# A change to a kernel

A Trainium2 kernel in raw Bass. Each change is traced through the code before it is run; then its result is given, and at the end why.

## The inputs

From the reference program:

~~~python
kernel_name = 'mk_decoder_preln_d1_seqx_r4_18d151'
~~~

The reference program's inputs, by name, type and shape:

~~~text
x: float32 [2, 512, 256]
ctx_512: float32 [2, 1024, 128]
L0_attn_Wq: float32 [256, 256]
L0_attn_Wkv: float32 [128, 256]
L0_attn_Wproj: float32 [256, 256]
L0_xattn_Wq: float32 [256, 1024]
L0_xattn_Wk: float32 [128, 1024]
L0_xattn_Wv: float32 [128, 1024]
L0_xattn_Wo: float32 [1024, 256]
L0_xattn_bo: float32 [256]
L0_ffn_gate_weight: float32 [32, 256]
L0_ffn_e_score_correction_bias: float32 [32]
L0_ffn_experts_gate_up: float32 [32, 256, 256]
L0_ffn_experts_down: float32 [32, 256, 128]
L0_ffn_shared_gate_w: float32 [256, 256]
L0_ffn_shared_up_w: float32 [256, 256]
L0_ffn_shared_down_w: float32 [256, 256]
~~~

## The kernel

This version passes the check below. Parts that the changes do not touch are left out, as marked.

~~~python
from contextlib import ExitStack
import numpy as np
import concourse.bass as bass
from concourse import mybir
ACT = mybir.ActivationFunctionType
ALU = mybir.AluOpType
AX = mybir.AxisListType
F32 = mybir.dt.float32
F32R = mybir.dt.float32r
BF16 = mybir.dt.bfloat16
P = 128
B, T, C = 2, 512, 256
TILES = T // P
NT = B * TILES
KC = C // P
EPS_LN = 1e-5
EPS_NORM = 1e-6
NH, NKV, HD = 16, 4, 16
REP = NH // NKV
QKH = NH + NKV
QKC = QKH * HD
QKV = QKC + NKV * HD
SCALE_A = HD ** -0.5
VW = HD + 1
OSTEP = 32
XH, XD, M, CD = 16, 64, 1024, 128
SCALE_X = XD ** -0.5
PAIRS = XH // 2
UNITS_X = B * PAIRS
QB = T // P
KB = M // P
QKV_X = (KC + 2) * P
WPAIR = QKV_X + C
JOBS = 5
NE, NI, GROUPS, TOP_GROUPS, TOP_K, ROUTE_SCALE, SHARED = 32, 128, 8, 4, 6, 2.5, 2
GS = NE // GROUPS
EXPERTS = NE + SHARED
WEXP = KC * 2 * NI + C
PARTS = 3
NONE, TAKEN = -1e30, 1e30
def mk_decoder(nc, ins, out):
    ctx = ExitStack()
    stage_a = ExitStack()
    with ctx:
        def sb(name, shape, dt, stack=ctx):
            return stack.enter_context(nc.sbuf_tensor(name, shape, dt))
        def sem(name):
            return ctx.enter_context(nc.semaphore(name))
        banks = ctx.enter_context(nc.psum_tensor("banks", [P, 8, 512], F32))
        ident = sb("ident", [P, P], F32)
# ... lines 51 to 63 left out
        def sa(name, shape, dt):
            return sb(name, shape, dt, stage_a)
# ... lines 66 to 71 left out
        cosv = sa("cosv", [P, TILES, HD], F32)
        sinv = sa("sinv", [P, TILES, HD], F32)
        mask = sa("mask", [P, 2, P], F32)
        xh = sa("xh", [P, KC, T], F32R)
        xl = sa("xl", [P, KC, T], F32R)
        qkv = sa("qkv", [P, TILES, QKV], F32)
        sq = sa("sq", [P, TILES, QKC], F32)
        ss = sa("ss", [P, TILES * QKH], F32)
        s0 = sa("s0", [P, TILES * QKH], F32)
        s1 = sa("s1", [P, TILES * QKH], F32)
        rn = sa("rn", [P, TILES * QKH], F32)
        qn = sa("qn", [P, TILES, QKH, HD], F32)
        ra = sa("ra", [P, TILES, QKH, HD], F32)
        rb = sa("rb", [P, TILES, QKH, HD], F32)
        hl = sa("hl", [P, TILES * QKH, 4, HD], F32R)
        qT = sa("qT", [64, NH, T], F32R)
        kT = sa("kT", [64, NKV, T], F32R)
        va = sa("va", [P, TILES, NKV, VW], F32)
        E = sa("E", [P, 2, 2, REP, P], F32)
        y = sa("y", [P, 2, C], F32)
        ri = sa("ri", [P, NH], F32)
        yh = sa("yh", [P, KC, P], F32R)
        yl = sa("yl", [P, KC, P], F32R)
        ctxT = sa("ctxT", [P, B * M], F32)
        stage_a.close()
        stage_b = ExitStack()
        def sx(name, shape, dt):
            return sb(name, shape, dt, stage_b)
# ... lines 100 to 126 left out
        def sf(name, shape, dt):
            return sb(name, shape, dt, stage_f)
# ... lines 129 to 162 left out
        YF_BANK, G_BANK, C_BANK, U_BANK = 0, 4, 6, 7
        S_BANK, PT_BANK, O_BANK, MISC = 0, 4, 6, 7
        Y_BANK, R_BANK = 0, 4
# ... lines 166 to 246 left out
        ones_ok = sem("ones_ok")
# ... lines 248 to 252 left out
        dve_step = sem("dve_step")
# ... lines 254 to 259 left out
        sq_ok = sem("sq_ok")
# ... lines 261 to 266 left out
        kswap_ok = sem("kswap_ok")
        qkT_ps = sem("qkT_ps")
        even_ok = sem("even_ok")
        odd_ok = sem("odd_ok")
        s_ps = sem("s_ps")
        exp_ok = sem("exp_ok")
        mcur_ok = sem("mcur_ok")
        mprev_ok = sem("mprev_ok")
        pv_done = sem("pv_done")
        y_ok = sem("y_ok")
        yT_ps = sem("yT_ps")
        yh_ok = sem("yh_ok")
        yl_ok = sem("yl_ok")
        proj_ps = sem("proj_ps")
        x1_ok = sem("x1_ok")
        out_done = sem("out_done")
        UNITS = TILES * NKV
        def prev_masks(n):
            return max(0, n - NKV)
        block = ctx.enter_context(nc.Block())
        @block.sync
        def _(sp):
            sp.dma_start(x_sb[:], ins["x"].rearrange("b (t p) c -> p (b t) c", p=P)).then_inc(x_in, 16)
            sp.dma_start(wqkv[:], ins["wqkv"].rearrange("(k p) n -> p k n", p=P)).then_inc(wa_in, 16)
            sp.dma_start(wp[:], ins["wp"].rearrange("(k p) n -> p k n", p=P)).then_inc(wa_in, 16)
            sp.dma_start(cosv[:], ins["cosv"].rearrange("(t p) d -> p t d", p=P)).then_inc(const_in, 16)
            sp.dma_start(sinv[:], ins["sinv"].rearrange("(t p) d -> p t d", p=P)).then_inc(const_in, 16)
            sp.dma_start(mask[:], ins["mask"]).then_inc(const_in, 16)
            sp.sem_inc(o_free, 1)
            sp.sem_inc(o_sum, 2)
            sp.sem_inc(y_used, 2)
            sp.sem_inc(nTl2_ok, 2)
            sp.sem_inc(nTl3_ok, 2)
            sp.dma_start(ctxT[:], ins["ctxT"]).then_inc(ctx_in, 16)
            def load_pair(pair):
                sp.dma_start(wraw[:, bass.ds(pair % 2, 1), :].rearrange("p o n -> p (o n)"),
                             ins["wx"][bass.ds(pair, 1)].rearrange("o p n -> p (o n)")).then_inc(wx_in, 16)
            sp.dma_start(wraw[:, 0], ins["wx"][0]).then_inc(wx_in, 16)
            sp.wait_ge(wx_in, 16)
            sp.dma_start(wraw[:, 1], ins["wx"][1]).then_inc(wx_in, 16)
            sp.wait_ge(x1_ok, NT)
            sp.dma_start(bo2[:], ins["bo2"]).then_inc(bo_in, 16)
            with sp.Fori(0, PAIRS - 2) as p:
                sp.wait_ge(wx_used, p + 1)
                sp.wait_ge(wx_in, p * 16 + 32)
                load_pair(p + 2)
            sp.wait_ge(x2_ok, B)
            sp.dma_start(wg[:], ins["wg"].rearrange("(k p) e -> p k e", p=P)).then_inc(gate_in, 16)
            sp.dma_start(ebias[:], ins["ebias"].partition_broadcast(P)).then_inc(gate_in, 16)
            sp.dma_start(sel[:], ins["sel"]).then_inc(gate_in, 16)
            for j in range(2):
                sp.dma_start(wf_raw[:, j], ins["wf"][j]).then_inc(wf_in[j], 16)
            with sp.Fori(1, EXPERTS // 2) as i:
                for j in range(2):
                    sp.wait_ge(wf_ok, i * 2 + j - 1)
                    sp.dma_start(wf_raw[:, j], ins["wf"][bass.ds(i * 2 + j, 1)].rearrange("o p n -> p (o n)"))\
                        .then_inc(wf_in[j], 16)
            o_v = out.rearrange("b (t p) c -> p (b t) c", p=P)
            for r in range(NT // 2):
                sp.wait_ge(y_fin, r + 1)
                sp.dma_start(o_v[:, 2 * r:2 * r + 2], y_out[:, 2 * r:2 * r + 2]).then_inc(out_done, 16)
            sp.wait_ge(out_done, 16 * (NT // 2))
        @block.gpsimd
        def _(pool):
            pool.memset(ident[:], 0.0).then_inc(ident_ok, 1)
            pool.wait_ge(ident_ok, 1)
            pool.affine_select(out=ident[:], in_=ident[:], compare_op=ALU.not_equal, fill=1.0, base=0,
                               pattern=[[-1, P]], channel_multiplier=1).then_inc(ident_ok, 1)
            pool.memset(va[:, :, :, HD:VW], 1.0).then_inc(ones_ok, 1)
            pool.wait_ge(wa_in, 32)
            pool.tensor_copy(wqkv_h[:], wqkv[:]).then_inc(wa_hi, 1)
            pool.tensor_copy(wp_h[:], wp[:]).then_inc(wa_hi, 1)
            pool.wait_ge(wa_hi, 2)
            pool.tensor_tensor(wqkv_l[:], wqkv[:], wqkv_h[:].bitcast(F32), ALU.subtract).then_inc(wa_ok, 1)
            pool.tensor_tensor(wp_l[:], wp[:], wp_h[:].bitcast(F32), ALU.subtract).then_inc(wa_ok, 1)
            pool.wait_ge(ctx_in, 16)
            pool.tensor_copy(ctx_h[:], ctxT[:]).then_inc(ctx_hi, 1)
            pool.wait_ge(ctx_hi, 1)
            pool.tensor_tensor(ctx_l[:], ctxT[:], ctx_h[:].bitcast(F32), ALU.subtract).then_inc(ctx_ok, 1)
            pool.wait_ge(const_in, 48)
            with pool.Fori(0, B) as b:
                pool.wait_ge(qn_ok, b + 1)
                for half in range(2):
                    lo, hi = (0, HD // 2) if half == 0 else (HD // 2, HD)
                    src = slice(HD // 2, HD) if half == 0 else slice(0, HD // 2)
                    pool.tensor_tensor(
                        rb[:, :, :, lo:hi], qn[:, :, :, src],
                        sinv[:, :, lo:hi].unsqueeze(2).broadcast_to([P, TILES, QKH, HD // 2]),
                        ALU.mult).then_inc(rope_b, 1)
                for n in range(UNITS):
                    pool.wait_ge(exp_ok, b * UNITS + n + 1)
                    pool.tensor_tensor(E[:, n % 2, 1], E[:, n % 2, 1],
                                       mask[:, 1, :].unsqueeze(1).broadcast_to([P, REP, P]),
                                       ALU.mult).then_inc(mcur_ok, 1)
            pool.wait_ge(x1_ok, NT)
            pool.memset(ones1[:], 1.0).then_inc(ones_ok, 1)
            psteps = [0]
            def split(h_out, l_out, raw, base, ready, waits):
                for s_, v_ in waits:
                    pool.wait_ge(s_, v_)
                pool.sem_inc(pool_go, 1)
                psteps[0] += 1
                pool.tensor_copy(h_out, raw).then_inc(pool_step, 1)
                pool.wait_ge(pool_step, base + psteps[0])
                pool.sem_inc(pool_go, 1)
                pool.tensor_tensor(l_out, raw, h_out.bitcast(F32), ALU.subtract).then_inc(*ready)
            def raw_w(pair, lo, hi):
                slot = bass.ds(pair % 2, 1) if not isinstance(pair, int) else slice(pair % 2, pair % 2 + 1)
                return wraw[:, slot, lo:hi].rearrange("p o n -> p (o n)")
            QK = (KC + 1) * P
            def split_wqk(pair, base, waits):
                split(wx_h[:, 0:QK], wx_l[:, 0:QK], raw_w(pair, 0, QK), base, (wqk_ok, 1), waits)
            def split_wv(pair, base, waits):
                split(wx_h[:, QK:], wx_l[:, QK:], raw_w(pair, QK, QKV_X), base, (wv_ok, 1), waits)
            def split_wo(pair, base):
                slot = bass.ds(pair, 1) if not isinstance(pair, int) else slice(pair, pair + 1)
                wh, wl = (w[:, slot, :].rearrange("p o n -> p (o n)") for w in (wo_h, wo_l))
                split(wh, wl, raw_w(pair, QKV_X, WPAIR), base, (wo_ok, 1), [])
                pool.wait_ge(wo_ok, pair + 1)
                pool.sem_inc(wx_used, 1)
            def double_q(unit, b):
                pool.wait_ge(qlo_ok, unit + 1)
                pool.sem_inc(pool_go, 1)
                pool.tensor_copy(q_ll[0:64, b, 1], q_ll[64:P, b, 1].bitcast(F32)).then_inc(q_low, 1)
                pool.wait_ge(q_low, unit + 1)
                pool.sem_inc(pool_go, 1)
                pool.tensor_copy(q_ll[64:P, b, 0], q_ll[0:64, b, 0].bitcast(F32)).then_inc(q_ok, 1)
                pool.wait_ge(q_ok, unit + 1)
            def split_v(unit, b, a, base):
                half = v_hl[:, b, 4 * a:4 * a + 4]
                split(half[:, :, :, 0], half[:, :, :, 1], v_raw[:, a].rearrange("p (k h d) -> p k h d", k=4, h=2), base,
                      (v_ok, 1), [(misc_out, unit * JOBS + 4 + a)])
                if a == 1:
                    pool.wait_ge(v_ok, unit * 2 + 2)
# ... lines 401 to 416 left out
            PER_PAIR = 7
# ... lines 418 to 443 left out
            with pool.Fori(0, PAIRS) as i:
                for b in range(B):
                    pool.wait_ge(onh_ok, i * 2 + b + 1)
                    pool.tensor_tensor(on_l[:, b], on[:, b], on_h[:, b].bitcast(F32), ALU.subtract).then_inc(onl_ok, 1)
            pool.wait_ge(x2_ok, B)
            pool.memset(identb[:], 0.0).then_inc(f_const, 1)
# ... lines 450 to 455 left out
            pool.wait_ge(wg_hi, 1)
            pool.tensor_tensor(wg_l[:], wg[:], wg_h[:].bitcast(F32), ALU.subtract).then_inc(wg_ok, 1)
            def split_expert(j, e):
                pool.tensor_copy(wf_h[:, j], wf_raw[:, j]).then_inc(wf_step, 1)
                pool.wait_ge(wf_step, e + 1)
                pool.tensor_tensor(wf_l[:, j], wf_raw[:, j], wf_h[:, j].bitcast(F32), ALU.subtract).then_inc(wf_ok, 1)
            for e in range(2):
                pool.wait_ge(wf_in[e], 16)
# ... lines 464 to 468 left out
                    pool.wait_ge(d_ps, i * 4 + 2 * j - 2)
                    pool.sem_inc(pool_go, 1)
                    split_expert(j, e)
        @block.scalar
        def _(act):
            def copy_yh(act, b, t):
                act.wait_ge(yT_ps, b * TILES + t + 1)
                act.activation(yh[:], banks[:, 2, 0:C].rearrange("p (k n) -> p k n", k=KC), ACT.Copy).then_inc(yh_ok, 1)
            act.wait_ge(var_ok, 1)
            act.activation(sd[:], ve[:], ACT.Sqrt).then_inc(sqrt_ok, 1)
            with act.Fori(0, B) as b:
                def copy_xh(t):
                    act.wait_ge(xT_ps, b * TILES + t + 1)
                    act.activation(xh[:, :, t * P:(t + 1) * P],
                                   banks[:, t % 2, 0:C].rearrange("p (k n) -> p k n", k=KC),
                                   ACT.Copy).then_inc(xh_ok, 1)
                def copy_qkv(t):
                    act.wait_ge(qkv_ps, b * TILES + t + 1)
                    act.activation(qkv[:, t, :], banks[:, 2 + t % 2, 0:QKV], ACT.Copy).then_inc(qkv_ok, 1)
                copy_xh(0)
                copy_xh(1)
                copy_qkv(0)
                copy_xh(2)
                copy_qkv(1)
                copy_xh(3)
                copy_qkv(2)
                copy_qkv(3)
                act.wait_ge(qkv_ok, (b + 1) * TILES)
                act.activation(sq[:], qkv[:, :, 0:QKC], ACT.Square).then_inc(sq_ok, 1)
                act.wait_ge(ones_ok, 1)
                act.activation(va[:, :, :, 0:HD], qkv[:, :, QKC:QKV].rearrange("p t (g d) -> p t g d", g=NKV),
                               ACT.Copy).then_inc(sq_ok, 1)
                act.wait_ge(ss_ok, b + 1)
                act.activation(s0[:], ss[:], ACT.Sqrt).then_inc(s0_ok, 1)
                act.wait_ge(r_ok, b + 1)
                act.activation(hl[:, :, 0:2, :], ra[:].rearrange("p t h d -> p (t h) d").unsqueeze(2)
                               .broadcast_to([P, TILES * QKH, 2, HD]), ACT.Copy).then_inc(hi_ok, 1)
                act.wait_ge(hl_ok, b + 1)
                kr = hl[:].rearrange("p (t h) c d -> p t h c d", t=TILES)[:, :, NH:QKH]
                act.activation(kr[:, :, :, 1, :], kr[:, :, :, 3, :].bitcast(F32), ACT.Copy).then_inc(kswap_ok, 1)
                act.activation(kr[:, :, :, 2, :], kr[:, :, :, 0, :].bitcast(F32), ACT.Copy).then_inc(kswap_ok, 1)
                for t in range(TILES):
                    act.wait_ge(qkT_ps, b * TILES + t + 1)
# ... lines 512 to 514 left out
                    act.activation(kT[:, 0:NKV:2, t * P:(t + 1) * P],
                                   banks[0:64, t % 2, 0:C].rearrange("p (h n) -> p h n", n=P),
                                   ACT.Copy).then_inc(even_ok, 1)
                for n in range(UNITS):
                    t, g = n // NKV, n % NKV
                    act.wait_ge(s_ps, b * UNITS + n + 1)
                    if n >= 2:
                        act.wait_ge(pv_done, b * UNITS + n - 1)
                    k0 = 0 if t else 1
                    r = 4 + 2 * (n % 2)
                    act.activation(E[:, n % 2, k0:2], banks[:, r + k0:r + 2, :].rearrange("p a (h n) -> p a h n", n=P),
                                   ACT.Exp, scale=SCALE_A).then_inc(exp_ok, 1)
                    if g == 1 and t >= 1:
                        copy_yh(act, b, t - 1)
                copy_yh(act, b, TILES - 1)
            act.wait_ge(var2_ok, 1)
            act.activation(sd[:], ve[:], ACT.Sqrt).then_inc(sqrt2_ok, 1)
            def turn_out(i, ps, ok):
                for j in range(2):
                    act.wait_ge(ps, i * 2 + j + 1)
                    act.activation(nT_h[:, :, bass.ds((i * 2 + j) * P, P)],
                                   banks[:, j, 0:C].rearrange("p (k n) -> p k n", k=KC), ACT.Copy).then_inc(ok, 1)
            with act.Fori(0, NT // 2) as i:
                turn_out(i, nT2_ps, nTh2_ok)
            def high_q(unit, b):
                act.wait_ge(misc_ps, unit * JOBS + 1)
                for h in range(2):
                    for rows in (slice(64 * h, 64 * h + 64), slice(64 - 64 * h, P - 64 * h)):
                        act.activation(q_hh[rows, b, h], banks[64 * h:64 * h + 64, MISC], ACT.Copy, scale=SCALE_X)\
                            .then_inc(mh_ok, 1)
            def high_k(unit, b, c):
                act.wait_ge(misc_ps, unit * JOBS + 2 + c)
                for h in range(2):
                    rows = slice(64 * h, 64 * h + 64)
                    act.activation(k_st[rows, b, h, c * 512:c * 512 + 512], banks[rows, MISC], ACT.Copy)\
                        .then_inc(mh_ok, 1)
            def copy_v(unit, a):
                act.wait_ge(misc_ps, unit * JOBS + 4 + a)
                if not (isinstance(unit, int) and unit == 0):
                    act.wait_ge(v_ok, unit * 2 - 1 + a)
                act.activation(v_raw[:, a], banks[:, MISC], ACT.Copy).then_inc(misc_out, 1)
            def exp_x(head, h, q):
                act.wait_ge(max_ok, head * QB + q + 1)
                act.activation(probs[:, h, q], banks[:, S_BANK + 2 * (q % 2):S_BANK + 2 * (q % 2) + 2]
                               .rearrange("p a n -> p (a n)"), ACT.Exp, bias=nmax[:, h * QB + q:h * QB + q + 1],
                               accum_out=sums[:, bass.ds(head * QB + q, 1)]).then_inc(ex_ok, 1)
            def high_p(head, kb):
                act.wait_ge(pT_ps, head * KB + kb + 1)
                act.activation(pT_h[:, kb % 4], banks[:, PT_BANK + kb % 2], ACT.Copy).then_inc(pTh_ok, 1)
            def copy_o(head, h, unit):
                act.wait_ge(o_ps, head + 1)
                rows = slice(64 * h, 64 * h + 64)
                act.activation(o_all[rows, bass.ds(unit, 1), :].rearrange("p o n -> p (o n)"), banks[0:64, O_BANK], ACT.Copy)
                act.wait_ge(o_sum, head + 1)
                act.activation(o_low[rows], banks[64:P, O_BANK], ACT.Copy).then_inc(o_free, 1)
            def half(unit, b, h, jobs, scored):
                head = unit * 2 + h
                for kb in range(KB):
                    high_p(head, kb)
                    if jobs and h == 0 and kb in (1, 3, 5):
                        if kb == 1:
                            high_q(unit + 1, 1 - b)
                        else:
                            high_k(unit + 1, 1 - b, kb // 2 - 1)
                    if jobs and h == 1 and kb in (1, 3):
                        copy_v(unit + 1, kb // 2)
                    if kb % 2 == 1 and scored:
                        exp_x(head + 1, 1 - h, kb // 2)
                copy_o(head, h, unit)
# ... lines 584 to 598 left out
            def spread_sums(unit, b):
                act.activation(rexp[:, b].rearrange("p q (h d) -> p q h d", h=2),
                               rsum[:, bass.ds(unit, 1)].rearrange("p o h q -> p q (o h)").unsqueeze(3)
                               .broadcast_to([P, QB, 2, XD]), ACT.Copy).then_inc(rexp_ok, 1)
# ... lines 603 to 626 left out
            def silu(n, c):
                act.wait_ge(g_ps, n + 1)
                act.activation(sg[:, c], banks[:, G_BANK + c], ACT.Silu).then_inc(sg_ok, 1)
            def high_h(n, c):
                act.wait_ge(hid_ok, n + 1)
                act.activation(hid_h[:, c], hid[:, c], ACT.Copy).then_inc(hh_ok, 1)
# ... lines 633 to 643 left out
            for r in range(2):
                act.activation(yT[:, r], banks[:, YF_BANK + r], ACT.Copy).then_inc(yT_a, 1)
        @block.vector
        def _(dve):
            def add_x1(dve, b, t):
                dve.wait_ge(proj_ps, b * TILES + t + 1)
                xt = x_sb[:, bass.ds(b * TILES + t, 1), :].rearrange("p o c -> p (o c)")
                dve.tensor_tensor(xt, banks[:, 3, 0:C], xt, ALU.add).then_inc(x1_ok, 1)
            steps = [0]
            def step(ins_, base=0):
                steps[0] += 1
                ins_.then_inc(dve_step, 1)
                dve.wait_ge(dve_step, base + steps[0])
# ... lines 657 to 662 left out
            step(last)
            dve.tensor_scalar(ve[:], mv[:, :, 1], EPS_LN, None, ALU.add).then_inc(var_ok, 1)
            dve.wait_ge(sqrt_ok, 1)
            step(dve.reciprocal(sr[:], sd[:]))
            step(dve.tensor_tensor(sr[:], sr[:], ve[:], ALU.mult))
            step(dve.tensor_tensor(sd[:], sd[:], sr[:], ALU.add))
            step(dve.tensor_scalar(sd[:], sd[:], 0.5, None, ALU.mult))
            step(dve.reciprocal(rstd[:], sd[:]))
            first = steps[0]
            PER_BATCH = 13
            with dve.Fori(0, B) as b:
                steps[0] = 0
                base = b * PER_BATCH + first
                def norm_x(t):
                    dve.tensor_scalar(xn[:, t % 2], x_sb[:, bass.ds(b * TILES + t, 1), :].rearrange("p o c -> p (o c)"),
                                      mv[:, bass.ds(b * TILES + t, 1), 0], rstd[:, bass.ds(b * TILES + t, 1)],
                                      ALU.subtract, ALU.mult).then_inc(xn_ok, 1)
                def low_x(t):
                    dve.wait_ge(xh_ok, b * TILES + t + 1)
                    dve.tensor_tensor(xl[:, :, t * P:(t + 1) * P],
                                      banks[:, t % 2, 0:C].rearrange("p (k n) -> p k n", k=KC),
                                      xh[:, :, t * P:(t + 1) * P].bitcast(F32), ALU.subtract).then_inc(xl_ok, 1)
                norm_x(0)
                norm_x(1)
                low_x(0)
                norm_x(2)
                low_x(1)
                norm_x(3)
                low_x(2)
                low_x(3)
                dve.wait_ge(sq_ok, 2 * b + 1)
                dve.tensor_reduce(ss[:], sq[:].rearrange("p t (h d) -> p (t h) d", d=HD), AX.X, ALU.add)\
                    .then_inc(ss_ok, 1)
                dve.wait_ge(s0_ok, b + 1)
                step(dve.tensor_scalar(s1[:], s0[:], 1e-30, None, ALU.max), base)
                step(dve.reciprocal(s1[:], s1[:]), base)
                step(dve.tensor_tensor(s1[:], s1[:], ss[:], ALU.mult), base)
                step(dve.tensor_tensor(s1[:], s1[:], s0[:], ALU.add), base)
                step(dve.tensor_scalar(s1[:], s1[:], 0.5, EPS_NORM, ALU.mult, ALU.add), base)
                step(dve.reciprocal(rn[:], s1[:]), base)
                dve.tensor_tensor(qn[:], qkv[:, :, 0:QKC].rearrange("p t (h d) -> p t h d", d=HD),
                                  rn[:].rearrange("p (t h) -> p t h", t=TILES).unsqueeze(3)
                                  .broadcast_to([P, TILES, QKH, HD]), ALU.mult).then_inc(qn_ok, 1)
                dve.wait_ge(qn_ok, b + 1)
                dve.wait_ge(const_in, 48)
                step(dve.tensor_tensor(ra[:], qn[:], cosv[:].unsqueeze(2).broadcast_to([P, TILES, QKH, HD]),
                                       ALU.mult), base)
                dve.wait_ge(rope_b, 2 * b + 2)
                dve.tensor_tensor(ra[:], ra[:], rb[:], ALU.add).then_inc(r_ok, 1)
                dve.wait_ge(hi_ok, b + 1)
                dve.wait_ge(r_ok, b + 1)
                dve.tensor_tensor(hl[:, :, 2:4, :], ra[:].rearrange("p t h d -> p (t h) d").unsqueeze(2)
                                  .broadcast_to([P, TILES * QKH, 2, HD]),
                                  hl[:, :, 0:2, :].bitcast(F32), ALU.subtract).then_inc(hl_ok, 1)
                for t in range(TILES):
                    dve.wait_ge(qkT_ps, b * TILES + t + 1)
                    dve.tensor_copy(qT[:, 1:NH:2, t * P:(t + 1) * P],
                                    banks[64:128, 4 + 2 * (t % 2):6 + 2 * (t % 2), :]
                                    .rearrange("p a (h n) -> p (a h) n", n=P))
                    dve.tensor_copy(kT[:, 1:NKV:2, t * P:(t + 1) * P],
                                    banks[64:128, t % 2, 0:C].rearrange("p (h n) -> p h n", n=P)).then_inc(odd_ok, 1)
                for n in range(UNITS):
                    t, g = n // NKV, n % NKV
                    if t:
                        dve.wait_ge(exp_ok, b * UNITS + n + 1)
                        dve.tensor_tensor(E[:, n % 2, 0], E[:, n % 2, 0],
                                          mask[:, 0, :].unsqueeze(1).broadcast_to([P, REP, P]),
                                          ALU.mult).then_inc(mprev_ok, 1)
                    if g == 1 and t >= 1:
                        dve.wait_ge(yh_ok, b * TILES + t)
                        dve.tensor_tensor(yl[:], banks[:, 2, 0:C].rearrange("p (k n) -> p k n", k=KC),
                                          yh[:].bitcast(F32), ALU.subtract).then_inc(yl_ok, 1)
                    if g == 2 and t >= 1:
                        add_x1(dve, b, t - 1)
                    if g == NKV - 1:
                        dve.wait_ge(pv_done, b * UNITS + n + 1)
                        o = banks[:, t % 2, :].rearrange("p (h w) -> p h w", w=OSTEP)
                        step(dve.reciprocal(ri[:], o[:, :, HD]), base)
                        dve.tensor_tensor(y[:, t % 2].rearrange("p (h d) -> p h d", d=HD), o[:, :, 0:HD],
                                          ri[:].unsqueeze(2).broadcast_to([P, NH, HD]), ALU.mult).then_inc(y_ok, 1)
                dve.wait_ge(yh_ok, (b + 1) * TILES)
                dve.tensor_tensor(yl[:], banks[:, 2, 0:C].rearrange("p (k n) -> p k n", k=KC),
                                  yh[:].bitcast(F32), ALU.subtract).then_inc(yl_ok, 1)
                add_x1(dve, b, TILES - 1)
                step(dve.memset(ri[:], 0.0), base)
                step(dve.memset(ri[:], 0.0), base)
                assert steps[0] == PER_BATCH, steps
            def spread(done, var_sem, sqrt_sem, base):
                for s_, v_ in done:
                    dve.wait_ge(s_, v_)
                for t in range(NT):
                    last = dve.bn_stats(stats[:, t, :], x_sb[:, t, :])
                step(last, base)
                for t in range(NT):
                    last = dve.bn_aggr(mv[:, t, :], stats[:, t, :])
                step(last, base)
                dve.tensor_scalar(ve[:], mv[:, :, 1], EPS_LN, None, ALU.add).then_inc(var_sem, 1)
                dve.wait_ge(sqrt_sem, 1)
                step(dve.reciprocal(sr[:], sd[:]), base)
                step(dve.tensor_tensor(sr[:], sr[:], ve[:], ALU.mult), base)
                step(dve.tensor_tensor(sd[:], sd[:], sr[:], ALU.add), base)
                step(dve.tensor_scalar(sd[:], sd[:], 0.5, None, ALU.mult), base)
                step(dve.reciprocal(rstd[:], sd[:]), base)
            def norm_turn(i, ok, hi, lo):
                for j in range(2):
                    tt = i * 2 + j
                    dve.tensor_scalar(xn[:, j], x_sb[:, bass.ds(tt, 1), :].rearrange("p o c -> p (o c)"),
                                      mv[:, bass.ds(tt, 1), 0], rstd[:, bass.ds(tt, 1)],
                                      ALU.subtract, ALU.mult).then_inc(ok, 1)
                for j in range(2):
                    tt = i * 2 + j
# ... lines 774 to 798 left out
            def max_x(head, h, q):
                dve.wait_ge(sx_ps, head * QB + q + 1)
                dve.tensor_reduce(nmax[:, h * QB + q:h * QB + q + 1],
                                  banks[:, S_BANK + 2 * (q % 2):S_BANK + 2 * (q % 2) + 2]
                                  .rearrange("p a n -> p (a n)"), AX.X, ALU.max, negate=True).then_inc(max_ok, 1)
            def low_p(head, kb):
                dve.wait_ge(pTh_ok, head * KB + kb + 1)
                dve.tensor_tensor(pT_l[:, kb % 4], banks[:, PT_BANK + kb % 2], pT_h[:, kb % 4].bitcast(F32),
                                  ALU.subtract).then_inc(pTl_ok, 1)
            def half(unit, b, h, jobs, scored, begun):
                head = unit * 2 + h
                for kb in range(KB):
                    if kb in (2, 4, 6) and scored:
                        max_x(head + 1, 1 - h, kb // 2)
                    low_p(head, kb)
                    if jobs and h == 0 and kb in (1, 3, 5):
                        if kb == 1:
                            low_q(unit + 1, 1 - b)
                        else:
                            low_k(unit + 1, 1 - b, kb // 2 - 1)
                if begun:
                    max_x(head + 2, h, 0)
# ... lines 821 to 892 left out
            def weigh_gate(n, c):
                dve.wait_ge(sg_ok, n + 1)
                dve.wait_ge(c_ps, n + 1)
                dve.tensor_tensor(gc[:, c], banks[:, C_BANK], sg[:, c], ALU.mult).then_inc(gc_ok, 1)
            def hidden(n, c):
                dve.wait_ge(u_ps, n + 1)
                dve.wait_ge(gc_ok, n + 1)
                dve.tensor_tensor(hid[:, c], banks[:, U_BANK], gc[:, c], ALU.mult).then_inc(hid_ok, 1)
                dve.wait_ge(hh_ok, n + 1)
                dve.tensor_tensor(hid_l[:, c], hid[:, c], hid_h[:, c].bitcast(F32), ALU.subtract).then_inc(hlo_ok, 1)
# ... lines 903 to 914 left out
        def _(pe):
            pe.wait_ge(ident_ok, 2)
            with pe.Fori(0, B) as b:
                def turn_x(t):
                    pe.wait_ge(xn_ok, b * TILES + t + 1)
                    for k in range(KC):
                        mm = pe.transpose(banks[:, t % 2, k * P:(k + 1) * P], xn[:, t % 2, k * P:(k + 1) * P], ident[:])
                    mm.then_inc(xT_ps, 1)
                def project_qkv(t):
                    pe.wait_ge(xl_ok, b * TILES + t + 1)
                    if t >= 2:
                        pe.wait_ge(qkv_ok, b * TILES + t - 1)
                    three_products(pe, banks[:, 2 + t % 2, 0:QKV],
                                   [(xh[:, k, t * P:(t + 1) * P], xl[:, k, t * P:(t + 1) * P],
                                     wqkv_h[:, k, :], wqkv_l[:, k, :]) for k in range(KC)]).then_inc(qkv_ps, 1)
# ... lines 930 to 957 left out
                def scores(n):
                    t, g = n // NKV, n % NKV
                    for j, kt in ((0, t - 1), (1, t)):
                        if kt >= 0:
                            mm = pe.matmul(banks[:, 4 + 2 * (n % 2) + j, :], kT[:, g, kt * P:(kt + 1) * P],
                                           qT[:, REP * g:REP * (g + 1), t * P:(t + 1) * P], start=True, stop=True)
                    mm.then_inc(s_ps, 1)
                def weigh(n):
                    t, g = n // NKV, n % NKV
                    pe.wait_ge(mcur_ok, b * UNITS + n + 1)
                    if t:
                        pe.wait_ge(mprev_ok, b * (UNITS - NKV) + prev_masks(n) + 1)
                    for r in range(REP):
                        h = REP * g + r
                        for j, kt in ((0, t - 1), (1, t)):
                            if kt >= 0:
                                mm = pe.matmul(banks[:, t % 2, h * OSTEP:h * OSTEP + VW], E[:, n % 2, j, r, :],
                                               va[:, kt, g, :], start=(j == 0 or t == 0), stop=(j == 1))
                    mm.then_inc(pv_done, 1)
                def turn_y(t):
                    pe.wait_ge(y_ok, b * TILES + t + 1)
                    for k in range(KC):
                        mm = pe.transpose(banks[:, 2, k * P:(k + 1) * P], y[:, t % 2, k * P:(k + 1) * P], ident[:])
                    mm.then_inc(yT_ps, 1)
                def project_y(t):
                    pe.wait_ge(yl_ok, b * TILES + t + 1)
                    if t:
                        pe.wait_ge(x1_ok, b * TILES + t)
                    three_products(pe, banks[:, 3, 0:C],
                                   [(yh[:, k, :], yl[:, k, :], wp_h[:, k, :], wp_l[:, k, :]) for k in range(KC)])\
                        .then_inc(proj_ps, 1)
                scores(0)
                for n in range(UNITS):
                    if n + 1 < UNITS:
                        scores(n + 1)
                    weigh(n)
                    if n >= NKV and n % NKV == 0:
                        turn_y(n // NKV - 1)
                    if n >= NKV and n % NKV == 1:
                        project_y(n // NKV - 1)
                turn_y(TILES - 1)
                project_y(TILES - 1)
            pe.wait_ge(x1_ok, NT)
            def turn(i, xn_sem, ps, lo):
                for j in range(2):
                    pe.wait_ge(xn_sem, i * 2 + j + 1)
                    pe.wait_ge(lo, i * 2 + j + 1)
                    for k in range(KC):
                        mm = pe.transpose(banks[:, j, k * P:(k + 1) * P], xn[:, j, k * P:(k + 1) * P], ident[:])
                    mm.then_inc(ps, 1)
            with pe.Fori(0, NT // 2) as i:
                turn(i, xn2_ok, nT2_ps, nTl2_ok)
            def begin(job):
                if not (isinstance(job, int) and job == 0):
                    pe.wait_ge(misc_out, job)
            def pair_cols(block):
                return slice(block * P, (block + 1) * P)
            def q_job(unit, pair, b):
                begin(unit * JOBS)
                pe.wait_ge(wqk_ok, pair + 1)
                src = slice(b * T, (b + 1) * T)
                three_products(pe, banks[:, MISC], [(wx_h[:, pair_cols(k)], wx_l[:, pair_cols(k)], nT_h[:, k, src],
                                                     nT_l[:, k, src]) for k in range(KC)]).then_inc(misc_ps, 1)
            def k_job(unit, b, c):
                begin(unit * JOBS + 1 + c)
                src = slice(b * M + c * 512, b * M + c * 512 + 512)
                wk = pair_cols(KC)
                three_products(pe, banks[:, MISC], [(wx_h[:, wk], wx_l[:, wk], ctx_h[:, src], ctx_l[:, src])])\
                    .then_inc(misc_ps, 1)
# ... lines 1027 to 1047 left out
            def turn_p(head, h, kb):
                if kb == 0:
                    pe.wait_ge(ex_ok, (head + 1) * QB)
                for q in range(QB):
                    mm = pe.transpose(banks[:, PT_BANK + kb % 2, q * P:(q + 1) * P],
                                      probs[:, h, q, kb * P:(kb + 1) * P], ident[:])
                mm.then_inc(pT_ps, 1)
# ... lines 1055 to 1065 left out
            def half(unit, pair, b, h, jobs, scored, begun):
                head = unit * 2 + h
                nb = 1 - b
                def score_next(q):
                    if scored:
                        score(head + 1, unit + h, b if h == 0 else nb, 1 - h, q)
                def job(i):
                    if jobs and h == 0:
                        q_job(unit + 1, pair + b, nb) if i == 0 else k_job(unit + 1, nb, i - 1)
                    if jobs and h == 1 and i < 2:
                        v_job(unit + 1, pair + b, nb, i)
                turn_p(head, h, 0)
                turn_p(head, h, 1)
                for q in range(1, QB):
                    job(q - 1)
                    score_next(q)
                    weigh_x(head, unit, b, h, 2 * q - 2)
                    turn_p(head, h, 2 * q)
                    weigh_x(head, unit, b, h, 2 * q - 1)
                    turn_p(head, h, 2 * q + 1)
                if begun:
                    score(head + 2, unit + 1, nb, h, 0)
                weigh_x(head, unit, b, h, 6)
                weigh_x(head, unit, b, h, 7)
# ... lines 1090 to 1101 left out
                    for h in range(2):
                        half(p * 2 + b, p, b, h, True, True, True)
            for b in range(B):
                for h in range(2):
                    half(UNITS_X - 2 + b, PAIRS - 1, b, h, b == 0, b + h < 2, b == 0)
            pe.wait_ge(wo_ok, PAIRS)
            pe.wait_ge(ones_ok, 2)
            pe.wait_ge(bo_in, 16)
            for c in range(2 * B):
                pe.matmul(banks[:, Y_BANK + c], ones1[:], bo2[:], start=True, stop=False, skip_group_check=True)
            with pe.Fori(0, PAIRS) as i:
                for b in range(B):
                    pe.wait_ge(rexp_ok, i * 2 + b + 1)
# ... lines 1115 to 1159 left out
                def product(bank, off):
                    return three_products(pe, banks[:, bank], [
                        (wf_h[:, j, k * 2 * NI + off:k * 2 * NI + off + NI],
                         wf_l[:, j, k * 2 * NI + off:k * 2 * NI + off + NI],
                         nT_h[:, k, src], nT_l[:, k, src]) for k in range(KC)])
# ... lines 1165 to 1204 left out
def three_products(pe, dst, parts):
    n = len(parts)
    for k, (ah, al, bh, bl) in enumerate(parts):
        pe.matmul(dst, ah, bh, start=(k == 0), stop=False)
        pe.matmul(dst, ah, bl, start=False, stop=False)
        mm = pe.matmul(dst, al, bh, start=False, stop=(k == n - 1))
    return mm
def rope_table():
    theta = (1.0 / 10000.0 ** (np.arange(0, HD, 2, dtype=np.float32) / np.float32(HD))).astype(np.float32)
    freqs = np.outer(np.arange(T, dtype=np.float32), theta).astype(np.float32)
    cos, sin = np.cos(freqs), np.sin(freqs)
    return (np.concatenate([cos, cos], axis=1).astype(np.float32),
            np.concatenate([-sin, sin], axis=1).astype(np.float32))
def band_mask():
    key, query = np.arange(P)[:, None], np.arange(P)[None, :]
    return np.stack([key > query, key <= query], axis=1).astype(np.float32)
def pair_weights(wq, wk, wv, wo):
    q = wq.reshape(KC, P, PAIRS, P).transpose(2, 1, 0, 3).reshape(PAIRS, P, KC * P)
    k = wk.reshape(P, PAIRS, P).transpose(1, 0, 2)
    v = wv.reshape(P, PAIRS, P).transpose(1, 0, 2)
    return np.concatenate([q, k, v, wo.reshape(PAIRS, P, C)], axis=2)
def expert_weights(gate_up, down, sh_gate, sh_up, sh_down):
    g = np.concatenate([gate_up[:, :NI], sh_gate.reshape(SHARED, NI, C)])
    u = np.concatenate([gate_up[:, NI:], sh_up.reshape(SHARED, NI, C)])
    d = np.concatenate([down, sh_down.reshape(C, SHARED, NI).transpose(1, 0, 2)])
    gu = np.concatenate([g, u], axis=1).transpose(0, 2, 1).reshape(EXPERTS, KC, P, 2 * NI).transpose(0, 2, 1, 3)
    return np.concatenate([gu.reshape(EXPERTS, P, KC * 2 * NI), d.transpose(0, 2, 1)], axis=2)
def selectors():
    one = np.equal(np.arange(PARTS * EXPERTS)[:, None] % EXPERTS, np.arange(EXPERTS)[None, :])
    return np.repeat(one, P, axis=1).astype(np.dtype("bfloat16"))
def kernel(**inputs):
# ... lines 1236 to 1256 left out
    ins = {k: nc.dram_tensor(f"{k}_dram", v.shape, mybir.dt.from_np(v.dtype), kind="ExternalInput").ap()
           for k, v in arrays.items()}
    out = nc.dram_tensor("out_dram", (B, T, C), F32, kind="ExternalOutput").ap()
# ... lines 1260 to 1263 left out
~~~

## The check

Each version is built for the chip and then run in the instruction-level simulator with its race detector on. The run must end, and the outputs must be finite and agree with the reference within bounds. A version can fail by a data race, a semaphore race, a deadlock, NaN or inf, wrong values, a read of memory that it has not written, or a refusal by the build. The simulator fills memory that was never written with NaN and refuses most reads of bytes that still belong to an earlier tile. The race detector takes semaphore waits and drains, with what follows from them, as order. Queue order serves between TensorE's matmuls and transposes, except in the row-tile case below; on another engine it does not order a compute instruction's write after an earlier compute instruction's read, whatever the distance. It also counts as data races, when nothing orders them, two engines on one PSUM bank and 32-partition quadrant, reads included; two matmuls from different row tiles of one tiling mode into one bank and quadrant; and two Pool instructions in which different Q7 cores both read or both write the same 16 partitions, the cores being counted from each operand's start partition. A wait on an engine's compute instruction covers its earlier compute instructions. Most reads of SBUF or PSUM bytes last written under another tensor's name are refused, padding included.

## Change 1, to the kernel above

~~~diff
--- before.py
+++ after.py
@@ -21,8 +21,7 @@
 QKC = QKH * HD
 QKV = QKC + NKV * HD
 SCALE_A = HD ** -0.5
-VW = HD + 1
-OSTEP = 32
+GW = REP * HD
 XH, XD, M, CD = 16, 64, 1024, 128
 SCALE_X = XD ** -0.5
 PAIRS = XH // 2
@@ -75,21 +74,19 @@
         xh = sa("xh", [P, KC, T], F32R)
         xl = sa("xl", [P, KC, T], F32R)
         qkv = sa("qkv", [P, TILES, QKV], F32)
-        sq = sa("sq", [P, TILES, QKC], F32)
         ss = sa("ss", [P, TILES * QKH], F32)
         s0 = sa("s0", [P, TILES * QKH], F32)
         s1 = sa("s1", [P, TILES * QKH], F32)
-        rn = sa("rn", [P, TILES * QKH], F32)
         qn = sa("qn", [P, TILES, QKH, HD], F32)
         ra = sa("ra", [P, TILES, QKH, HD], F32)
         rb = sa("rb", [P, TILES, QKH, HD], F32)
         hl = sa("hl", [P, TILES * QKH, 4, HD], F32R)
         qT = sa("qT", [64, NH, T], F32R)
         kT = sa("kT", [64, NKV, T], F32R)
-        va = sa("va", [P, TILES, NKV, VW], F32)
+        va = sa("va", [P, TILES, NKV, REP, 2 * GW], F32)
         E = sa("E", [P, 2, 2, REP, P], F32)
-        y = sa("y", [P, 2, C], F32)
-        ri = sa("ri", [P, NH], F32)
+        y = sa("y", [P, 2, KC, P], F32)
+        ri = sa("ri", [GW, P], F32)
         yh = sa("yh", [P, KC, P], F32R)
         yl = sa("yl", [P, KC, P], F32R)
         ctxT = sa("ctxT", [P, B * M], F32)
@@ -270,19 +267,15 @@
         odd_ok = sem("odd_ok")
         s_ps = sem("s_ps")
         exp_ok = sem("exp_ok")
-        mcur_ok = sem("mcur_ok")
-        mprev_ok = sem("mprev_ok")
+        mask_ok = sem("mask_ok")
         pv_done = sem("pv_done")
         y_ok = sem("y_ok")
-        yT_ps = sem("yT_ps")
         yh_ok = sem("yh_ok")
         yl_ok = sem("yl_ok")
         proj_ps = sem("proj_ps")
         x1_ok = sem("x1_ok")
         out_done = sem("out_done")
         UNITS = TILES * NKV
-        def prev_masks(n):
-            return max(0, n - NKV)
         block = ctx.enter_context(nc.Block())
         @block.sync
         def _(sp):
@@ -332,7 +325,10 @@
             pool.wait_ge(ident_ok, 1)
             pool.affine_select(out=ident[:], in_=ident[:], compare_op=ALU.not_equal, fill=1.0, base=0,
                                pattern=[[-1, P]], channel_multiplier=1).then_inc(ident_ok, 1)
-            pool.memset(va[:, :, :, HD:VW], 1.0).then_inc(ones_ok, 1)
+            pool.memset(va[:], 0.0).then_inc(ones_ok, 1)
+            pool.wait_ge(ones_ok, 1)
+            for r in range(REP):
+                pool.memset(va[:, :, :, r, GW + r * HD:GW + (r + 1) * HD], 1.0).then_inc(ones_ok, 1)
             pool.wait_ge(wa_in, 32)
             pool.tensor_copy(wqkv_h[:], wqkv[:]).then_inc(wa_hi, 1)
             pool.tensor_copy(wp_h[:], wp[:]).then_inc(wa_hi, 1)
@@ -353,11 +349,6 @@
                         rb[:, :, :, lo:hi], qn[:, :, :, src],
                         sinv[:, :, lo:hi].unsqueeze(2).broadcast_to([P, TILES, QKH, HD // 2]),
                         ALU.mult).then_inc(rope_b, 1)
-                for n in range(UNITS):
-                    pool.wait_ge(exp_ok, b * UNITS + n + 1)
-                    pool.tensor_tensor(E[:, n % 2, 1], E[:, n % 2, 1],
-                                       mask[:, 1, :].unsqueeze(1).broadcast_to([P, REP, P]),
-                                       ALU.mult).then_inc(mcur_ok, 1)
             pool.wait_ge(x1_ok, NT)
             pool.memset(ones1[:], 1.0).then_inc(ones_ok, 1)
             psteps = [0]
@@ -472,8 +463,10 @@
         @block.scalar
         def _(act):
             def copy_yh(act, b, t):
-                act.wait_ge(yT_ps, b * TILES + t + 1)
-                act.activation(yh[:], banks[:, 2, 0:C].rearrange("p (k n) -> p k n", k=KC), ACT.Copy).then_inc(yh_ok, 1)
+                act.wait_ge(y_ok, b * UNITS + (t + 1) * NKV)
+                if t:
+                    act.wait_ge(proj_ps, b * TILES + t)
+                act.activation(yh[:], y[:, t % 2], ACT.Copy).then_inc(yh_ok, 1)
             act.wait_ge(var_ok, 1)
             act.activation(sd[:], ve[:], ACT.Sqrt).then_inc(sqrt_ok, 1)
             with act.Fori(0, B) as b:
@@ -494,10 +487,12 @@
                 copy_qkv(2)
                 copy_qkv(3)
                 act.wait_ge(qkv_ok, (b + 1) * TILES)
-                act.activation(sq[:], qkv[:, :, 0:QKC], ACT.Square).then_inc(sq_ok, 1)
-                act.wait_ge(ones_ok, 1)
-                act.activation(va[:, :, :, 0:HD], qkv[:, :, QKC:QKV].rearrange("p t (g d) -> p t g d", g=NKV),
-                               ACT.Copy).then_inc(sq_ok, 1)
+                act.activation(rb[:].rearrange("p t h d -> p t (h d)"), qkv[:, :, 0:QKC], ACT.Square).then_inc(sq_ok, 1)
+                act.wait_ge(ones_ok, REP + 1)
+                for r in range(REP):
+                    last = act.activation(va[:, :, :, r, r * HD:(r + 1) * HD],
+                                          qkv[:, :, QKC:QKV].rearrange("p t (g d) -> p t g d", g=NKV), ACT.Copy)
+                last.then_inc(sq_ok, 1)
                 act.wait_ge(ss_ok, b + 1)
                 act.activation(s0[:], ss[:], ACT.Sqrt).then_inc(s0_ok, 1)
                 act.wait_ge(r_ok, b + 1)
@@ -524,7 +519,7 @@
                     r = 4 + 2 * (n % 2)
                     act.activation(E[:, n % 2, k0:2], banks[:, r + k0:r + 2, :].rearrange("p a (h n) -> p a h n", n=P),
                                    ACT.Exp, scale=SCALE_A).then_inc(exp_ok, 1)
-                    if g == 1 and t >= 1:
+                    if g == 2 and t >= 1:
                         copy_yh(act, b, t - 1)
                 copy_yh(act, b, TILES - 1)
             act.wait_ge(var2_ok, 1)
@@ -669,7 +664,7 @@
             step(dve.tensor_scalar(sd[:], sd[:], 0.5, None, ALU.mult))
             step(dve.reciprocal(rstd[:], sd[:]))
             first = steps[0]
-            PER_BATCH = 13
+            PER_BATCH = 7 + UNITS
             with dve.Fori(0, B) as b:
                 steps[0] = 0
                 base = b * PER_BATCH + first
@@ -691,7 +686,7 @@
                 low_x(2)
                 low_x(3)
                 dve.wait_ge(sq_ok, 2 * b + 1)
-                dve.tensor_reduce(ss[:], sq[:].rearrange("p t (h d) -> p (t h) d", d=HD), AX.X, ALU.add)\
+                dve.tensor_reduce(ss[:], rb[:].rearrange("p t h d -> p (t h) d"), AX.X, ALU.add)\
                     .then_inc(ss_ok, 1)
                 dve.wait_ge(s0_ok, b + 1)
                 step(dve.tensor_scalar(s1[:], s0[:], 1e-30, None, ALU.max), base)
@@ -699,9 +694,9 @@
                 step(dve.tensor_tensor(s1[:], s1[:], ss[:], ALU.mult), base)
                 step(dve.tensor_tensor(s1[:], s1[:], s0[:], ALU.add), base)
                 step(dve.tensor_scalar(s1[:], s1[:], 0.5, EPS_NORM, ALU.mult, ALU.add), base)
-                step(dve.reciprocal(rn[:], s1[:]), base)
+                step(dve.reciprocal(s0[:], s1[:]), base)
                 dve.tensor_tensor(qn[:], qkv[:, :, 0:QKC].rearrange("p t (h d) -> p t h d", d=HD),
-                                  rn[:].rearrange("p (t h) -> p t h", t=TILES).unsqueeze(3)
+                                  s0[:].rearrange("p (t h) -> p t h", t=TILES).unsqueeze(3)
                                   .broadcast_to([P, TILES, QKH, HD]), ALU.mult).then_inc(qn_ok, 1)
                 dve.wait_ge(qn_ok, b + 1)
                 dve.wait_ge(const_in, 48)
@@ -721,31 +716,35 @@
                                     .rearrange("p a (h n) -> p (a h) n", n=P))
                     dve.tensor_copy(kT[:, 1:NKV:2, t * P:(t + 1) * P],
                                     banks[64:128, t % 2, 0:C].rearrange("p (h n) -> p h n", n=P)).then_inc(odd_ok, 1)
+                def mask_unit(n):
+                    k0 = 0 if n // NKV else 1
+                    dve.wait_ge(exp_ok, b * UNITS + n + 1)
+                    dve.tensor_tensor(E[:, n % 2, k0:2], E[:, n % 2, k0:2],
+                                      mask[:, k0:2, :].unsqueeze(2).broadcast_to([P, 2 - k0, REP, P]),
+                                      ALU.mult).then_inc(mask_ok, 1)
+                def norm_y(n):
+                    t, g = n // NKV, n % NKV
+                    dve.wait_ge(pv_done, b * UNITS + n + 1)
+                    if n:
+                        dve.wait_ge(y_ok, b * UNITS + n)
+                    step(dve.reciprocal(ri[:], banks[GW:2 * GW, n % 2, 0:P]), base)
+                    dve.tensor_tensor(y[GW * (g % 2):GW * (g % 2) + GW, t % 2, g // 2], banks[0:GW, n % 2, 0:P], ri[:],
+                                      ALU.mult).then_inc(y_ok, 1)
+                def low_y(t):
+                    dve.wait_ge(yh_ok, b * TILES + t + 1)
+                    dve.wait_ge(y_ok, b * UNITS + (t + 1) * NKV)
+                    dve.tensor_tensor(yl[:], y[:, t % 2], yh[:].bitcast(F32), ALU.subtract).then_inc(yl_ok, 1)
+                mask_unit(0)
                 for n in range(UNITS):
-                    t, g = n // NKV, n % NKV
-                    if t:
-                        dve.wait_ge(exp_ok, b * UNITS + n + 1)
-                        dve.tensor_tensor(E[:, n % 2, 0], E[:, n % 2, 0],
-                                          mask[:, 0, :].unsqueeze(1).broadcast_to([P, REP, P]),
-                                          ALU.mult).then_inc(mprev_ok, 1)
-                    if g == 1 and t >= 1:
-                        dve.wait_ge(yh_ok, b * TILES + t)
-                        dve.tensor_tensor(yl[:], banks[:, 2, 0:C].rearrange("p (k n) -> p k n", k=KC),
-                                          yh[:].bitcast(F32), ALU.subtract).then_inc(yl_ok, 1)
-                    if g == 2 and t >= 1:
-                        add_x1(dve, b, t - 1)
-                    if g == NKV - 1:
-                        dve.wait_ge(pv_done, b * UNITS + n + 1)
-                        o = banks[:, t % 2, :].rearrange("p (h w) -> p h w", w=OSTEP)
-                        step(dve.reciprocal(ri[:], o[:, :, HD]), base)
-                        dve.tensor_tensor(y[:, t % 2].rearrange("p (h d) -> p h d", d=HD), o[:, :, 0:HD],
-                                          ri[:].unsqueeze(2).broadcast_to([P, NH, HD]), ALU.mult).then_inc(y_ok, 1)
-                dve.wait_ge(yh_ok, (b + 1) * TILES)
-                dve.tensor_tensor(yl[:], banks[:, 2, 0:C].rearrange("p (k n) -> p k n", k=KC),
-                                  yh[:].bitcast(F32), ALU.subtract).then_inc(yl_ok, 1)
+                    if n + 1 < UNITS:
+                        mask_unit(n + 1)
+                    norm_y(n)
+                    if n >= NKV and n % NKV == 1:
+                        low_y(n // NKV - 1)
+                    if n >= NKV and n % NKV == 3:
+                        add_x1(dve, b, n // NKV - 1)
+                low_y(TILES - 1)
                 add_x1(dve, b, TILES - 1)
-                step(dve.memset(ri[:], 0.0), base)
-                step(dve.memset(ri[:], 0.0), base)
                 assert steps[0] == PER_BATCH, steps
             def spread(done, var_sem, sqrt_sem, base):
                 for s_, v_ in done:
@@ -964,21 +963,15 @@
                     mm.then_inc(s_ps, 1)
                 def weigh(n):
                     t, g = n // NKV, n % NKV
-                    pe.wait_ge(mcur_ok, b * UNITS + n + 1)
-                    if t:
-                        pe.wait_ge(mprev_ok, b * (UNITS - NKV) + prev_masks(n) + 1)
-                    for r in range(REP):
-                        h = REP * g + r
-                        for j, kt in ((0, t - 1), (1, t)):
-                            if kt >= 0:
-                                mm = pe.matmul(banks[:, t % 2, h * OSTEP:h * OSTEP + VW], E[:, n % 2, j, r, :],
-                                               va[:, kt, g, :], start=(j == 0 or t == 0), stop=(j == 1))
+                    pe.wait_ge(mask_ok, b * UNITS + n + 1)
+                    if n >= 2:
+                        pe.wait_ge(y_ok, b * UNITS + n - 1)
+                    tiles = [(j, kt) for j, kt in ((0, t - 1), (1, t)) if kt >= 0]
+                    for j, kt in tiles:
+                        for r in range(REP):
+                            mm = pe.matmul(banks[:, n % 2, 0:P], va[:, kt, g, r], E[:, n % 2, j, r, :],
+                                           start=((j, r) == (tiles[0][0], 0)), stop=((j, r) == (1, REP - 1)))
                     mm.then_inc(pv_done, 1)
-                def turn_y(t):
-                    pe.wait_ge(y_ok, b * TILES + t + 1)
-                    for k in range(KC):
-                        mm = pe.transpose(banks[:, 2, k * P:(k + 1) * P], y[:, t % 2, k * P:(k + 1) * P], ident[:])
-                    mm.then_inc(yT_ps, 1)
                 def project_y(t):
                     pe.wait_ge(yl_ok, b * TILES + t + 1)
                     if t:
@@ -991,11 +984,8 @@
                     if n + 1 < UNITS:
                         scores(n + 1)
                     weigh(n)
-                    if n >= NKV and n % NKV == 0:
-                        turn_y(n // NKV - 1)
-                    if n >= NKV and n % NKV == 1:
+                    if n >= NKV and n % NKV == 2:
                         project_y(n // NKV - 1)
-                turn_y(TILES - 1)
                 project_y(TILES - 1)
             pe.wait_ge(x1_ok, NT)
             def turn(i, xn_sem, ps, lo):
@@ -1105,7 +1095,7 @@
                 for h in range(2):
                     half(UNITS_X - 2 + b, PAIRS - 1, b, h, b == 0, b + h < 2, b == 0)
             pe.wait_ge(wo_ok, PAIRS)
-            pe.wait_ge(ones_ok, 2)
+            pe.wait_ge(ones_ok, REP + 2)
             pe.wait_ge(bo_in, 16)
             for c in range(2 * B):
                 pe.matmul(banks[:, Y_BANK + c], ones1[:], bo2[:], start=True, stop=False, skip_group_check=True)
~~~

### Trace

1. The diff, hunk by hunk.
- Constants: `VW`, `OSTEP` go; `GW = REP * HD` = 64.
- Tensors: `sq`, `rn` go; `va` becomes [P,4,4,4,128] F32; `y` [P,2,2,128]; `ri` [64,128].
- Semaphores: `mcur_ok`, `mprev_ok`, `yT_ps` go; `mask_ok` comes.
- Pool: `va` zeroed, then four memsets of ones; the mask multiply leaves Pool.
- ACT: `copy_yh` reads `y`; squares go to `rb`; `va` gets four copies; `copy_yh` moves to g == 2.
- DVE: `ss` from `rb`; reciprocal into `s0`; new `mask_unit`, `norm_y`, `low_y`; `PER_BATCH = 7 + UNITS`.
- PE: `weigh` has `va` stationary, writing banks 0/1, columns 0:128; `turn_y` goes; `ones_ok` target is 6.

2. Space. `va` was 4·4·17·4 = 1088 bytes per partition and is now 4·4·4·128·4 = 32768. `sq` freed 4·320·4 = 5120, `rn` 320; `ri` grows from 64 to 512. Net growth is about 26.7 KB. Printed stage-A tensors: cosv 256, sinv 256, mask 1024, xh and xl 4096 each, qkv 4·384·4 = 6144, ss, s0, s1 960, qn, ra, rb 15360, hl 80·4·16·4 = 20480, qT 16·512·4 = 32768, kT 8192, va 32768, E 2·2·4·128·4 = 8192, y 2048, ri 512, yh and yl 2048, ctxT 8192. The sum is 147392 bytes. The tensors of lines 51 to 63 and 66 to 71 are left out, so the total cannot be formed. The removal of `sq` and `rn` and reuse of `rb` read as a fit to the limit. Stage B reuses these addresses after `stage_a.close()`, so its tensors overlay different stage-A ones; that is taken up in step 10.

3. Ones and zeros in `va`. Pool memsets all, waits `ones_ok` 1, then four memsets: total 5. ACT waits `ones_ok, REP + 1` = 5. The later `ones1` memset makes 6; PE waits `REP + 2` = 6. Could a wait at 1 be met by different increments? Only the first memset can give 1, since the others follow the wait. Do the four ones-memsets both write the same 16 partitions from different cores? Each operand starts at partition 0, so the same core serves the same partitions. The columns 64 + 16r are disjoint too. The wait at 5 needs all of them. Closed by the counts.

4. `va` content. Stationary for r: columns 0:64 carry v in 16r:16r+16, columns 64:128 carry ones in 16r block. `matmul(out, lhsT, rhs)`: lhsT `va[:, kt, g, r]` is [128 keys, 128]; rhs `E[:, n%2, j, r, :]` is [128 keys, 128 queries]. Out is [128, 128]: rows 16r..16r+15 hold numerators of head r, rows 64+16r.. hold its sums, replicated. Other r add zeros. Accumulating over r and j gives the right thing. Flags: for t = 0, tiles = [(1,0)], start at (1,0), stop at (1,3). For t ≥ 1, start at (0,0), stop at (1,3). One group per bank, no interleaved group in that bank; `scores(n+1)` goes to banks 4 to 7. Both operands are F32, as before. For batch 1, does the ACT copy to `va` race with batch 0's `weigh` reads? ACT's last `copy_yh` in batch 0 waited `y_ok` 16, which follows `pv_done` 16 through DVE. Closed. PE reads `va` of this batch after `mask_ok`, from DVE after `exp_ok`, an ACT increment later than the copies. Closed; a wait on ACT's instruction covers its earlier ones.

5. `rb` as squares. ACT writes `rb` in batch 0 after `qkv_ok`; DVE reads it after `sq_ok` 1; `ss_ok` rises. Pool then writes `rb` after `qn_ok`, which DVE raises after the reduce. In batch 1, ACT overwrites `rb` while batch 0's DVE add read it: ACT waited `r_ok` 1 in batch 0. Pool's writes precede `r_ok` through `rope_b`. Is the DVE wait `sq_ok 2*b + 1` ambiguous? Increments: square, then the last va copy, both ACT, in order, as before. The rearrangement "p t h d -> p t (h d)" is dense. Closed.

6. `s0` as reciprocal target. DVE reads `s0` in step 1 and step 4, each stepped; writing `s0` afterwards is ordered by `step`. `qn` reads it after the step. In batch 1, ACT writes `s0` after `ss_ok` 2. The batch-0 `qn` multiply raised `qn_ok`, waited for by DVE before it goes on, so `ss_ok` 2 covers it. `s0_ok` gates the reads. Closed.

7. Masks. `mask_unit(n)` multiplies E slot n%2, k0:2, by `mask[:, k0:2, :]` unsqueezed at 2: [P, 2-k0, 1, P] broadcast to REP. In and E are four-dimensional at most (P, a, h, n), a three-free-dimension pattern, legal. Exp of unit n+2 rewrites the slot: ACT waits `pv_done` b·16+n-1 for n ≥ 2, i.e. unit n-2's `weigh` done, which waited its mask. For n = 0 of batch 1: ACT's last `copy_yh` waited `y_ok` 16, after `pv_done` 16. Closed. `mask` arrival: DVE waited `const_in` 48. The E operands and `mask` all start at partition 0.

8. PSUM banks 0 and 1. Unit n writes bank n%2; DVE reads it in `norm_y(n)`. PE for n ≥ 2 waits `y_ok` b·16+n-1, so unit n-2's multiply is done; the reciprocal is earlier. For n = 0, 1, banks 0/1 were earlier read by the `qkT` copies (kT even by ACT, odd by DVE). `mask_unit(0)` and (1) come after DVE's copies, and after `exp_ok`, later than ACT's. Closed. In batch 1, `turn_x` writes banks 0/1 after `xn_ok`, which DVE raises after all of batch 0's `norm_y`; `norm_x` on the same queue follows the `add_x1` but does `xn_ok` cover the earlier y multiplies? A wait on an engine's instruction covers earlier ones, and `low_y(3)` waited `y_ok` 16. After the loops, `turn` waits `x1_ok` NT. Bank 2 no longer carries yT. Bank 3 projection: `x1_ok` as before.

9. `norm_y`. Reciprocal reads `banks[64:128, n%2, 0:128]`, writes `ri[0:64]`; shifting partitions 64 to 0 with 64 lanes is as the `qT` copies do from 64:128. The multiply reads one PSUM input at 0 and `ri` at 0, and writes `y` at 64·(g%2): one SBUF input, one PSUM input, so the two-PSUM-input rule is kept. WAR on `ri`: unit n waits `y_ok` n before the reciprocal. For n = 0 of batch 1, `low_y(3)` waited `y_ok` 16. RAW closed by `step`. Layout: channel index h·16+d = 64g + 16r + d, so k = g//2 and partition 64(g%2)+16r+d, the transposed y directly. Steps: 6 + 1 (ra) + 16 = 23 = 7 + UNITS; no memsets remain. Closed.
`y` slot t%2 at t+2: written by `norm_y(4(t+2))`. Readers of slot t: `copy_yh(t)` on ACT and `low_y(t)` on DVE. `low_y(t)` runs at n = 4(t+1)+1 after `yh_ok`; its completion against the later write? PE's `project_y(t)` at n = 4(t+1)+2 waits `yl_ok`, and DVE's `add_x1` at n = 4(t+1)+3 waits `proj_ps`, before unit 4(t+2). Closed by that chain.10. The ACT and DVE buffers behind `y`. `yh` rewrite: `copy_yh(t)` waits `proj_ps` b·4+t, so `project_y(t-1)` is done, and it had waited `yl_ok`, so `low_y(t-1)` had finished reading `yh`. At t = 0 of batch 1, ACT waited `xT_ps` 5, which follows `xn_ok`, which follows `add_x1` with its `proj_ps` 4. `yl` rewrite: `low_y(t)` follows `add_x1(t-1)`, which waited `proj_ps`. `yl[:]` takes two SBUF inputs, both at partition 0.
Stage change: `x1_ok` 8 comes after `proj_ps` 8 and every stage-A reader printed. Where `wraw` and `ctx_h`, written early, are allocated is in left-out lines; nothing printed places them over stage A.

11. Deadlock run at t = 1, n = 4 to 7. ACT: exp 4, 5, 6, then `copy_yh(0)` needing `y_ok` 4, then exp 7. DVE at n = 5: mask 6 (exp 6, issued before the copy), `norm_y(5)`, `low_y(0)` needing `yh_ok` 1. Exp 6 needs `pv_done` 5 and `s_ps` 7; PE issues `scores(6)` before `weigh(5)`. PE at n = 6: `weigh(6)` needs `mask_ok` 7 and `y_ok` 5, both present, then `project_y(0)` needs `yl_ok` 1. `scores(7)` was issued before `weigh(6)`, so exp 7 and mask 7 go ahead. `add_x1(0)` at n = 7 waits a projection that PE issues before `weigh(7)`. The tail: `copy_yh(3)` on `y_ok` 16, `low_y(3)`, `project_y(3)`, `add_x1(3)`: no cycle. `scores(n+1)` overwrites banks read by exp n-1, covered by `weigh(n-1)`'s `mask_ok`.

12. Weighing. No fault was found in order, counts, layout or accumulation. The residual doubt is the SBUF total, which the left-out tensors prevent forming. The riskiest new access is the rewrite of `banks[:, n % 2, 0:P]` by `weigh(n)` against `norm_y(n-2)`; the Trainium skill's PSUM page makes any two engines meeting on a bank and quadrant an error, and `pe.wait_ge(y_ok, b * UNITS + n - 1)` closes it. The forecast is a pass, with a build refusal for space as the next most likely result.

Verdict before the run: it passes the check (chance of passing: 82 in 100).

### Result

The version passed the check.

## Why change 1 passed

A near version failed with a data race:

~~~text
RaceCondition: Single-core race (core 0)
WRITE(ri) without proper synchronization with prior op READ(ri) which is DVE instruction #53, but this WRITE is only synchronized with DVE instructions through #52.
Prior Instruction I-1593 : DVE TensorTensor wait:S[dve_step]>=R[DVE_tmp_1590] out=[dt.float32@y_set:[[512, 64], [1, 128]]] in=[dt.float32@banks_set:[[4096, 64], [1, 128]], dt.float32@ri_set:[[128, 64], [1, 128]]] op=AluOpType.mult  update:S[y_ok]++1
Current Instruction I-1599 : DVE Reciprocal wait:S[pv_done]>=R[DVE_tmp_1584] out=[dt.float32@ri_set:[[128, 64], [1, 128]]] in=[dt.float32@banks_set+262656:[[4096, 64], [1, 128]]]  update:S[dve_step]++1
~~~

From that version to this one:

~~~diff
--- before.py
+++ after.py
@@ -726,4 +726,6 @@
                     t, g = n // NKV, n % NKV
                     dve.wait_ge(pv_done, b * UNITS + n + 1)
+                    if n:
+                        dve.wait_ge(y_ok, b * UNITS + n)
                     step(dve.reciprocal(ri[:], banks[GW:2 * GW, n % 2, 0:P]), base)
                     dve.tensor_tensor(y[GW * (g % 2):GW * (g % 2) + GW, t % 2, g // 2], banks[0:GW, n % 2, 0:P], ri[:],
~~~

The easiest place to break is `ri`, a single [64,128] buffer that `norm_y` now rewrites for each of the 16 units of a batch, back to back on one engine. `step` orders the reciprocal before its own multiply, but not that multiply's read before the next unit's reciprocal. The rule, from the check's statement, is that queue order on VectorE does not order a write after an earlier read.

`dve.wait_ge(y_ok, b * UNITS + n)` supplies the order: each multiply raises `y_ok`, so unit n waits for unit n-1's. At batch 1's n = 0, batch 0's `low_y(TILES - 1)` has already waited for all 16; at batch 0's n = 0 no earlier multiply has read `ri`.

The near version lacks only that wait. Its message names I-1593, a TensorTensor reading `ri` from bank 0 (unit 0), and I-1599, a Reciprocal writing `ri` from bank 1 (unit 1), synchronised only through #52 while the read is #53. `pv_done` could not help: `weigh(n)` waits on `y_ok` only for unit n-2, and `weigh(1)` not at all.

Before the change the reciprocal rewrote `ri` once per t and two memsets rewrote it at the end of a batch; between each multiply and the next write of `ri` VectorE waited on `yh_ok`, which followed `yT_ps` and so `y_ok`.

On a chip. No chip run of this version is shown, and a pass in the simulator leaves that open.

The trace in hindsight. The forecast was right. Step 9 decided it: it asked about the write-after-read on `ri`, closed it with "unit n waits `y_ok` n before the reciprocal", and closed batch 1's n = 0 through `low_y(3)`. The near version's run confirms that this wait is needed.

The counts hold: 147392 bytes of printed stage-A tensors, 23 steps per batch, `ones_ok` 5 and then 6.

Step 12 ranked the PSUM bank rewrite as the riskiest access rather than `ri`. Steps 2 and 10 left the SBUF total and the overlays open because of left-out lines; the pass settles both for the build and the simulator.

To carry over. When a change makes one small scratch buffer turn over every unit instead of every tile, check that a completion wait, not VectorE queue order or a semaphore lagging two units, covers the last read before each rewrite.
